# A change to a kernel

A Trainium2 kernel in raw Bass. Each change is traced through the code before it is run; then its result is given, and at the end why.

## The inputs

From the reference program:

~~~python
kernel_name = 'mk_seq_postln_d2_jaxref_r4_0a384d'
~~~

The reference program's inputs, by name, type and shape:

~~~text
L0_attn_x: float32 [4, 2048, 256]
L0_attn_qkv_w: float32 [768, 256]
L0_attn_out_w: float32 [256, 256]
L0_attn_hex_w: float32 [6, 256]
L0_attn_hamming_lambda_logit: float32 []
L0_attn_q6_w: float32 [6, 256]
L0_attn_transforms: float32 [7, 6, 6]
L0_attn_transform_weights: float32 [16, 7]
L0_attn_scale_logit: float32 []
L0_attn_sips_alpha: float32 [1]
L0_attn_sips_beta: float32 [1]
L0_ffn_kernel: float32 [256, 256]
L0_ffn_bias: float32 [256]
L0_ffn_a: float32 [256, 16]
L0_ffn_b: float32 [16, 256]
L1_attn_Wq: float32 [256, 256]
L1_attn_Wk: float32 [256, 256]
L1_attn_Wv: float32 [256, 256]
L1_attn_Wo: float32 [256, 256]
L1_ffn_W_r: float32 [256, 256]
L1_ffn_W_k: float32 [256, 256]
L1_ffn_W_v: float32 [256, 256]
L1_ffn_mu_r: float32 [256]
L1_ffn_mu_k: float32 [256]
~~~

## The kernel

This version passes the check below. Parts that the changes do not touch are left out, as marked.

~~~python
from contextlib import ExitStack
import concourse.bass as bass
from concourse import mybir
F32 = mybir.dt.float32
BF16 = mybir.dt.bfloat16
I32 = mybir.dt.int32
ACT = mybir.ActivationFunctionType
ALU = mybir.AluOpType
AX = mybir.AxisListType
B, T, D = 4, 2048, 256
H, HD = 16, 16
P = 128
DC = D // P
TG = 512
GB = T // TG
TT = TG // P
KB = T // P
CB = TG // P
HQ = 4
NHQ = H // HQ
# ... lines 21 to 27 left out
KEEP = 3.0e38
# ... lines 29 to 31 left out
def wait(eng, sem, value, passed, apart=False):
    eng.wait_ge(sem, value)
    if apart or eng.engine in APART:
        eng.sem_inc(passed, 1)
# ... lines 36 to 41 left out
    def done(self, ins):
        ins.then_inc(self.sem, self.unit)
    def wait(self, eng, item, apart=False):
        wait(eng, self.sem, (item + (1 + self.CREDIT)) * self.unit, self.passed, apart)
# ... lines 46 to 51 left out
    def done(self, ins, slot):
        ins.then_inc(self.sems[slot], 16)
    def wait(self, eng, slot, use):
        wait(eng, self.sems[slot], (use + 2) * self.unit, self.passed)
# ... lines 56 to 64 left out
class Phase:
# ... lines 66 to 77 left out
    def count(self, name, unit=1):
        return Count(self.sem(name), self.passed, unit)
    def stores(self, name, slots, n=1):
        return Stores([self.sem(f"{name}{i}") for i in range(slots)], self.passed, n)
def setup_phase(nc, kn, ins):
    with ExitStack() as ctx:
        ph = Phase(nc, ctx, "setup")
        loaded, done, exps, pe_done, pool_done = (ph.sem(n) for n in ("loaded", "done", "exps", "pe_done", "pool_done"))
# ... lines 86 to 94 left out
        sc = ph.sb("sc", [P, 8])
# ... lines 96 to 99 left out
        zero = ph.sb("zero", [P, T], BF16)
        zeroed = ph.sem("zeroed")
        block = ctx.enter_context(nc.Block())
        @block.sync
        def _(sp):
# ... lines 105 to 110 left out
            sp.dma_start(sc[:, 0:4], ins["scalars"]).then_inc(loaded, 16)
            sp.wait_ge(zeroed, 1)
            n = 0
            for part in range(3):
                for half in range(B * H // 32):
                    sp.dma_start(kn["shift_d"][part, half * 32:half * 32 + 32, :], zero[0:32, :]).then_inc(zeroed, 16)
# ... lines 117 to 119 left out
        def _(pool):
            pool.memset(zero[:], 0.0).then_inc(zeroed, 1)
# ... lines 122 to 124 left out
        def _(act):
            act.wait_ge(loaded, 16 * 9)
            act.activation(sc[:, 4:6], sc[:, 0:2], ACT.Exp, scale=-1.0).then_inc(exps, 1)
# ... lines 128 to 134 left out
        def _(dve):
# ... lines 136 to 139 left out
            dve.tensor_tensor(tw[:], tw[:], mx[:].unsqueeze(2).to_broadcast([NF, H, 7]), ALU.subtract).then_inc(exps, 1)
# ... lines 141 to 145 left out
            ch.link(dve, dve.tensor_scalar(sc[:, 4:6], sc[:, 4:6], 1.0, None, ALU.add))
            ch.link(dve, dve.reciprocal(sc[:, 6:8], sc[:, 4:6]))
            ch.link(dve, dve.tensor_scalar(sc[:, 6:7], sc[:, 6:7], 0.5, None, ALU.mult))
            ch.link(dve, dve.tensor_scalar(sc[:, 7:8], sc[:, 7:8], 1.0 / 3.0, None, ALU.mult))
            ch.link(dve, dve.tensor_copy(kn["alpha"][:], sc[:, 2:3]))
            ch.link(dve, dve.reciprocal(kn["rbeta"][:], sc[:, 3:4]))
            ch.link(dve, dve.tensor_reduce(sm[:], tw[:], AX.X, ALU.add))
            ch.link(dve, dve.reciprocal(sm[:], sm[:]))
            ch.link(dve, dve.tensor_tensor(tw[:], tw[:], sm[:].unsqueeze(2).to_broadcast([NF, H, 7]), ALU.mult))
            for h in range(H):
                ch.link(dve, dve.tensor_tensor(prod[:, h], tr[:], tw[:, h:h + 1, :].to_broadcast([NF, 6, 7]), ALU.mult))
            ch.link(dve, dve.tensor_reduce(mh[:], prod[:], AX.X, ALU.add))
            for h in range(H):
                ch.link(dve, dve.tensor_scalar(kn["C"][:, h, 0:6], kn["ident"][0:NF, 0:6], sc[0:NF, 6:7], None, ALU.mult))
            ch.link(dve, dve.tensor_scalar(kn["C"][:, :, 6:12], mh[:], sc[0:NF, 7:8], None, ALU.mult))
# ... lines 161 to 165 left out
            ch.link(dve, dve.tensor_reduce(bnd[:, 0:1], kn["ps"][:, 0, 0:H], AX.X, ALU.max))
# ... lines 167 to 172 left out
            m, s0, rest = wmax[:, 1:2], scale[:, 0:1], scale[:, 1:2]
            ch.link(dve, dve.tensor_scalar(s0, m, 1.0 / 7.0, None, ALU.mult))
            ch.link(dve, dve.scalar_tensor_tensor(rest, s0, -8.0, m, ALU.mult, ALU.add))
            ch.link(dve, dve.tensor_tensor(rest, rest, s0, ALU.add))
            ch.link(dve, dve.scalar_tensor_tensor(s0, rest, 1.0 / 7.0, s0, ALU.mult, ALU.add))
            ch.link(dve, dve.reciprocal(rest, s0))
            wf = w[:].rearrange("p c n -> p (c n)")
            ch.link(dve, dve.tensor_scalar(wf, wf, rest, None, ALU.mult))
# ... lines 181 to 184 left out
def project_phase(nc, kn, layer, w, x_d, NB=B):
# ... lines 186 to 188 left out
    NTB = GB * NTL
    N, NG = NB * NTB, NB * GB
    R = 4
    RP = 8 if rope else NTL
# ... lines 193 to 197 left out
    with ExitStack() as ctx:
        ph = Phase(nc, ctx, f"proj{layer}")
        w_in, x_in = ph.sem("w_in"), [ph.sem(f"x_in{i}") for i in range(GB)]
        ones_set = ph.sem("ones_set")
        xt_ps, xt_sb = ph.count("xt_ps"), ph.count("xt_sb")
        prj = ph.count("prj")
        hi, rest, mid, low = (ph.count(n) for n in ("hi", "rest", "mid", "low"))
        parts_out = [ph.sem(f"parts_out{i}") for i in range(RP)]
        v_ps, v_sb = ph.count("v_ps"), ph.count("v_sb")
        v_out = ph.stores("v_out", 2, NHQ)
        feat = ph.count("feat")
        mul, rot = ph.count("mul"), ph.count("rot")
        sq, norm, nmax = (ph.count(n) for n in ("sq", "norm", "nmax"))
# ... lines 211 to 215 left out
        rem = ph.sb("rem", [P, R, TG])
        vs = ph.sb("vs", [P, 2, TT, H, VW])
        if rope:
            xs = ph.sb("xs", [P, GB, TT, D])
            qcos, qsin = (ph.sb(n, [P, R, TG]) for n in ("qcos", "qsin"))
            cos_s, sin_s = ph.sb("cos", [P, T]), ph.sb("sin", [P, T])
            sqr = ph.sb("sqr", [P, R, TG], BF16)
# ... lines 223 to 227 left out
        ps = kn["ps"]
        block = ctx.enter_context(nc.Block())
        def tile_of(J):
            G, j = divmod(J, NTL)
            kind, m = tiles[j]
            return G, G // GB, G % GB, j, kind, m, rows_of[kind], J % R, J % RP
# ... lines 234 to 244 left out
        def _(sp):
# ... lines 246 to 256 left out
            for J in range(N):
                G, b, gq, j, kind, m, n, r, rp = tile_of(J)
                low.wait(sp, J)
# ... lines 260 to 281 left out
            for J in range(N - RP, N):
# ... lines 283 to 286 left out
        def _(pool):
            for c in (low, rot):
                c.start(pool)
            for s in range(N + L_LOW):
                if rope and s < N:
# ... lines 292 to 294 left out
                if s >= L_LOW:
                    G, b, gq, j, kind, m, n, r, rp = tile_of(s - L_LOW)
                    mid.wait(pool, s - L_LOW)
                    low.done(pool.tensor_tensor(parts[0:n, rp, 2], rem[0:n, r], parts[0:n, rp, 1], ALU.subtract))
# ... lines 299 to 302 left out
        def _(act):
            for c in (xt_sb, hi, v_sb, feat, sq):
# ... lines 305 to 324 left out
            for s in range(N + L_HI):
                if rope and 1 <= s <= N:
                    others(*divmod(s - 1, NTL))
                if s >= L_HI:
# ... lines 329 to 331 left out
                    if rope:
                        rot.wait(act, J)
                        hi.done(act.activation(parts[0:n, rp, 0], qcos[0:n, r], ACT.Copy))
                        norm.wait(act, (J - R) // 2)
                        sq.done(act.activation(sqr[:, r], qcos[:, r], ACT.Square))
                    elif kind == "g":
# ... lines 338 to 340 left out
                        hi.done(act.activation(parts[0:n, rp, 0], f12[:, G % 2], ACT.Copy))
                    else:
                        prj.wait(act, J)
                        hi.done(act.activation(parts[0:n, rp, 0], ps[0:n, PRJ0 + r], ACT.Copy))
# ... lines 345 to 347 left out
        def _(pe):
# ... lines 349 to 361 left out
            for s in range(N + L_NORM):
                if s < N:
# ... lines 364 to 368 left out
                    elif j == 0:
                        pe.wait_ge(x_in[gq], 16 * (b + 1))
                    if rope:
                        mul.wait(pe, J - R + 1 - m)
                    else:
                        rest.wait(pe, J - R)
# ... lines 375 to 391 left out
                if rope and s >= L_NORM and s % 2 == 1:
# ... lines 393 to 395 left out
                    for m in range(2):
                        mm = pe.matmul(ps[:, NORM], kn["headsum"][:], sqr[:, (s - L_NORM + m) % R], start=m == 0, stop=m == 1)
                    norm.done(mm)
        @block.vector
        def _(dve):
            for c in (rest, mid, mul, nmax):
# ... lines 402 to 405 left out
            for s in range(N + max(L_MID, L_NORM + 1)):
                if rope and s < N and s % 2 == 1:
# ... lines 408 to 410 left out
                    for J in (s - 1, s):
                        r, other = J % R, (J ^ 1) % R
                        hi.wait(dve, J - R)
                        rest.wait(dve, J - R)
                        sq.wait(dve, J - R)
                        dve.tensor_tensor(qcos[:, r], ps[:, PRJ0 + r], cos_s[:, cols], ALU.mult)
                        mul.done(dve.tensor_tensor(qsin[:, r], ps[:, PRJ0 + other], sin_s[:, cols], ALU.mult))
                if L_REST <= s < N + L_REST:
                    J = s - L_REST
                    G, b, gq, j, kind, m, n, r, rp = tile_of(J)
                    hi.wait(dve, J)
                    low.wait(dve, J - R)
                    src = qcos[:, r] if rope else f12[:, G % 2] if kind == "g" else ps[0:n, PRJ0 + r]
                    rest.done(dve.tensor_tensor(rem[0:n, r], src, parts[0:n, rp, 0], ALU.subtract))
                if L_MID <= s < N + L_MID:
                    J = s - L_MID
                    G, b, gq, j, kind, m, n, r, rp = tile_of(J)
                    rest.wait(dve, J)
                    mid.done(dve.tensor_copy(parts[0:n, rp, 1], rem[0:n, r]))
# ... lines 430 to 434 left out
            if rope:
                nmax.wait(dve, N // 2 - 1)
# ... lines 437 to 443 left out
def load_stacks(eng, kn, layer, b, quad, c, st, sem, by_head=False):
    n = 0
    def load(stack, name, per, first, shared=False):
        nonlocal n
        wide = HQ * per
        at = b * (GB * per) + c * per if shared else b * (GB * NHQ * wide) + c * (NHQ * wide) + quad * wide
        for part in range(NPART):
# ... lines 451 to 453 left out
            src = src[:, bass.ds(at, per if shared else wide), :]
            for h in range(HQ if by_head and not shared else 1):
                if shared:
                    rows, dst = src.rearrange("s r t -> r s t"), into
                elif by_head:
# ... lines 459 to 461 left out
                if first:
                    rows = rows.to_broadcast([per, n_s, rows.shape[-1]])
# ... lines 464 to 471 left out
def even_steps():
    steps = []
    for g in range(GB):
        d = g * CB
        for kb in range(d):
            steps.append(([(g, kb, 0, 0, TG)], []))
            if kb == 0 and g % 2 == 1:
                steps.append(([(g - 1, d - 2, 2 * P, 0, 2 * P), (g, d + 2, 2 * P, 2 * P, 2 * P)], [0, 2 * P]))
        steps.append(([(g, d, 0, 0, TG)], [0]))
        steps.append(([(g, d + 3, 3 * P, 0, P), (g, d + 1, P, P, 3 * P)], [0, P]))
    return steps
def attend_phase(nc, kn, layer, w=None):
    steps = even_steps()
    NST = len(steps)
    ends = [[g for g in range(GB) if max(i for i, (ps_, _) in enumerate(steps) if any(p[0] == g for p in ps_)) == s] for s in range(NST)]
    kept_at = [sum(1 for _, m in steps[:s] if m) for s in range(NST)]
    N_SET = B * NHQ
    N = N_SET * NST
    NG = N_SET * GB
    ND = sum(1 for _, m in steps if m)
    R = 4
    LAG = 2
    QU, KU = 3, 6
    QK0, E0, O0 = 0, 4, 6
    tiles = [("g", 0), ("q", 0), ("q", 1), ("k", 0), ("k", 1), ("f", 0), ("f", 1)]
    NTL = len(tiles)
    kinds = tiles + [("v", 0), ("v", 1)]
    NU = len(kinds)
    NX = (B - 1) * GB if layer == 0 else 0
    plan = ["9a 9b", "12a 12b 12b 13a", "13b 14a 14b 15a", "15b 16a 16b 19a", "24a 24b 24b 25a", "25b 26a", "26b 27a", "27b 28a 28b 29a", "29b 30a 30b 31a"]
    slots = {}
    for u, places in enumerate(plan):
        places = places.split()
        for i, p in enumerate(places):
            slots.setdefault(p, []).append((u, i, i == len(places) - 1))
    bank_of = {u: O0 + (1 if 1 <= u <= 3 else 0) for u in range(NU)}
    behind = {0: 0, 1: 1, 4: 2}
    ahead = {2: 0, 3: 3, 0: 8}
    def pieces(S, place):
        it, s = divmod(S, NST)
        return [(it * NU + u, i, last) for u, i, last in slots.get(f"{s}{place}", [])] if 0 <= it < NX else []
    def unit_at(S):
        ended = [j for j, i, last in pieces(S, "a") + pieces(S, "b") if last]
        return ended[0] if ended else None
    def unit(j):
        X, u = divmod(j, NU)
        kind, m = kinds[u]
        return X, kind, m, X * NTL + u, {"q": P, "k": P, "f": 96, "g": NF, "v": P}[kind], bank_of[u]
    SR, FR = (QROWS, FROWS + 3) if layer == 0 else (QROWS + 3, 0)
    with ExitStack() as ctx:
        ph = Phase(nc, ctx, f"att{layer}")
        ones_in = ph.sem("ones_in")
        stacks_in = [ph.sem(f"stacks_in{u}") for u in range(QU)]
        qk = ph.count("qk")
        th = ph.count("th")
        ex = ph.count("ex")
        sc = ph.count("sc")
        pr = ph.count("pr")
        kept = ph.count("kept")
        pv = ph.count("pv")
        o_tr, o_rc, o_mul, o_n = (ph.count(n) for n in ("o_tr", "o_rc", "o_mul", "o_n"))
        padded = ph.sem("padded")
        o_out = ph.stores("o_out", 2, HQ)
        q_s = ph.sb("q", [SR, QU, HQ, TG], BF16)
        k_s = ph.sb("k", [SR, KU, HQ, TG], BF16)
        v_s = ph.sb("v", [P, KU, CB, HQ * VW])
        if layer == 0:
            f_s = ph.sb("f", [FR, QU, HQ, TG], BF16)
            g_s = ph.sb("g", [FR, KU, TG], BF16)
            tanh_s = ph.sb("tanh", [P, 2, HQ, TG])
        prob = ph.sb("prob", [P, R, HQ, TG])
        NTB = TG // VW
        ot_s, oq_s = (ph.sb(n, [P, 2, NTB, VW]) for n in ("ot", "oq"))
        rc_s = ph.sb("rc", [P, 2, NTB])
        on_s = ph.sb("on", [P, 2, TG])
        if layer == 0:
            w_in, x_in, ones_set = ph.sem("w_in"), [ph.sem(f"x_in{u}") for u in range(2)], ph.sem("ones_set")
            bg_ps, bg_ev = ph.count("bg_ps"), ph.count("bg_ev")
            hi, rest, mid, low = (ph.count(n) for n in ("hi", "rest", "mid", "low"))
            parts_out, v_out = ph.stores("parts_out", 2), ph.stores("v_out", 2, NHQ)
            wq_s, wk_s, wv_s = (ph.sb(n, [P, DC, D]) for n in ("wq", "wk", "wv"))
            w12_s = ph.sb("w12", [P, DC, NF])
            xt_s = ph.sb("xt", [P, 2, DC, TG])
            f12 = ph.sb("f12", [NF, 2, TG])
            raw = ph.sb("raw", [P, 2, TG])
            rem = ph.sb("rem", [P, TG])
            parts = ph.sb("parts", [P, 2, 3, TG], BF16)
            vs = ph.sb("vs", [P, 2, 2, H, VW])
        ps = kn["ps"]
        N_LOAD = NPART * (4 if layer == 0 else 2) + 2
        block = ctx.enter_context(nc.Block())
        def at(S):
            it, s = divmod(S, NST)
            return (it, s) + steps[s]
        def blocks(t, masked):
            first, step = masked[0], masked[1] - masked[0] if len(masked) > 1 else P
            return t[..., first:first + step * len(masked)].rearrange("... (m n) -> ... m n", n=step)[..., 0:P]
        @block.sync
        def _(sp):
            def load(n):
                it, c = divmod(n, GB)
                qu, ku, sem = n % QU, n % KU, stacks_in[n % QU]
                st = {"q": q_s[:, qu], "k": k_s[:, ku]}
                if layer == 0:
                    st.update(f=f_s[:, qu], g=g_s[:, ku])
                done = load_stacks(sp, kn, layer, it // NHQ, it % NHQ, c, st, sem)
                shift = st["f"][FROWS:FROWS + 3] if layer == 0 else st["q"][QROWS:QROWS + 3]
                sp.dma_start(shift, kn["shift_d"][:, it * HQ:(it + 1) * HQ, c * TG:(c + 1) * TG]).then_inc(sem, 16)
                sp.dma_start(v_s[:, ku], kn["v_d"][it, :, c * CB:(c + 1) * CB, :]).then_inc(sem, 16)
                assert done + 2 == N_LOAD
            def load_x(X):
                b, gq = X // GB + 1, X % GB
                sp.dma_start(xt_s[:, X % 2], w["xt"][:, :, b * T + gq * TG:b * T + (gq + 1) * TG]).then_inc(x_in[X % 2], 16)
            def store_unit(j):
                X, kind, m, tile, n, bank = unit(j)
                b, gq = X // GB + 1, X % GB
                if kind == "v":
                    bg_ev.wait(sp, j)
                    for q in range(NHQ):
                        at_kb = gq * CB + 2 * m
                        v_out.done(sp.dma_start(kn["v_d"][b * NHQ + q, :, at_kb:at_kb + 2, :],
                                                vs[:, m, :, q * HQ:(q + 1) * HQ, :].rearrange("p t h n -> p t (h n)")), m)
                    if m == 1 and X + 2 < NX:
                        load_x(X + 2)
                else:
                    low.wait(sp, tile)
# ... lines 598 to 605 left out
            def store_o(n):
                it, g = divmod(n, GB)
                o_n.wait(sp, n)
# ... lines 609 to 612 left out
            if layer == 0:
                parts_out.start(sp)
                v_out.start(sp)
                sp.dma_start(g_s[FROWS:FROWS + 3], kn["ones_d"][:, 0:KU * TG].rearrange("p (u t) -> p u t", u=KU)).then_inc(ones_in, 16)
            else:
                sp.dma_start(k_s[QROWS:QROWS + 3], kn["ones_d"][:, 0:KU * HQ * TG].rearrange("p (u h t) -> p u h t", u=KU, h=HQ)).then_inc(ones_in, 16)
            for n in range(QU):
# ... lines 620 to 625 left out
            for S in range(N + 8):
                if 4 <= S < N + 4:
                    it, s, *_ = at(S - 4)
                    for g in ends[s]:
                        n = it * GB + g
                        if n + QU < NG:
                            o_tr.wait(sp, n)
                            b = (n + QU) // (GB * NHQ)
                            if layer == 0 and b > 0 and (n + QU) // GB % NHQ == 0:
                                projected((b - 1) * GB + (n + QU) % GB)
                            load(n + QU)
                if 5 <= S < N + 5 and unit_at(S - 5) is not None:
                    store_unit(unit_at(S - 5))
                if 7 <= S < N + 7:
                    it, s, *_ = at(S - 7)
                    for g in ends[s]:
                        store_o(it * GB + g)
            for u in range(2):
                o_out.wait(sp, u, NG // 2 - 1)
        @block.tensor
        def _(pe):
            for c in (qk, ex, pv) + ((bg_ps,) if layer == 0 else ()):
                c.start(pe)
            pe.wait_ge(ones_in, 16)
            def project(j, i, done):
                X, kind, m, tile, n, bank = unit(j)
                if i == 0:
                    if j == 0:
                        pe.wait_ge(w_in, 64)
                    if kind == "g":
                        pe.wait_ge(x_in[X % 2], 16 * (X // 2 + 1))
                    bg_ev.wait(pe, j - 1)
                    if j % NU in behind:
                        o_tr.wait(pe, X * GB + behind[j % NU])
                half, c = divmod(i, DC)
                cols = slice(half * D, (half + 1) * D)
                if kind == "f":
                    cols = slice(i * D, (i + 1) * D)
                    mm = pe.matmul(ps[0:n, bank, cols], kn["Cq"][:].rearrange("p q e h -> p (q e h)")[:, m * n:(m + 1) * n], f12[:, X % 2, cols], start=True, stop=True)
                elif kind == "g":
                    mm = pe.matmul(ps[0:n, bank], w12_s[:, c, :], xt_s[:, X % 2, c], start=c == 0, stop=c == DC - 1)
                elif kind == "v":
                    at_t = slice((2 * m + half) * P, (2 * m + half + 1) * P)
                    mm = pe.matmul(ps[:, bank, cols], xt_s[:, X % 2, c, at_t], wv_s[:, c, :], start=c == 0, stop=c == DC - 1)
                else:
                    lhs = (wq_s if kind == "q" else wk_s)[:, c, m * P:(m + 1) * P]
                    mm = pe.matmul(ps[0:n, bank, cols], lhs, xt_s[:, X % 2, c, cols], start=c == 0, stop=c == DC - 1)
                if done:
                    bg_ps.done(mm)
            def pieces_at(S, place):
                for j, i, last in pieces(S, place):
                    project(j, i, last)
            def scores(S, pair):
                it, _, pieces, _ = at(S)
                if pieces[0][1] == 0 and pair == 0:
                    n = it * GB + pieces[0][0]
                    pe.wait_ge(stacks_in[n % QU], (n // QU + 1) * (16 * N_LOAD))
                if layer == 1:
                    pr.wait(pe, 2 * S + pair - 3)
                elif pair == 0:
                    th.wait(pe, S - 1)
                for h in (2 * pair, 2 * pair + 1):
                    bank = QK0 + (h if layer == 0 else 2 * ((2 * S + pair) % 3) + h % 2)
                    for g, kb, q0, col, w in pieces:
                        n, c = it * GB + g, it * GB + kb // CB
                        keys = k_s[:, c % KU, h, (kb % CB) * P:(kb % CB + 1) * P]
                        mm = pe.matmul(ps[:, bank, col:col + w], keys, q_s[:, n % QU, h, q0:q0 + w], start=True, stop=True)
# ... lines 693 to 709 stand in the diff
                else:
                    pr.wait(pe, S * 2 + 1)
                for g, kb, q0, col, w in pieces:
                    n, c = it * GB + g, it * GB + kb // CB
                    if kb == 0:
                        o_tr.wait(pe, n - 2)
                        X = it - 1 if g == 0 else it
                        if g in ahead and 0 <= X < NX:
                            bg_ev.wait(pe, X * NU + ahead[g])
                    for h in range(HQ):
                        mm = pe.matmul(ps[VW * h:VW * (h + 1), O0 + n % 2, q0:q0 + w], v_s[:, c % KU, kb % CB, h * VW:(h + 1) * VW], prob[:, S % R, h, col:col + w], start=kb == 0, stop=g in ends[s] and (g, kb) == [p[:2] for p in pieces if p[0] == g][-1])
                pv.done(mm)
            scores(0, 0)
            scores(0, 1)
            for S in range(N + LAG):
                if layer == 1 and S + 1 < N:
                    scores(S + 1, 0)
                if S >= LAG:
                    weigh(S - LAG)
                if layer == 0 and S < N:
                    extra(S, 0)
                    extra(S, 1)
                    pieces_at(S, "a")
                    if S + 1 < N:
                        scores(S + 1, 0)
                if S + 1 < N:
                    scores(S + 1, 1)
                if layer == 0 and S < N:
                    extra(S, 2)
                    pieces_at(S, "b")
                    extra(S, 3)
        @block.scalar
        def _(act):
            for c in (th, pr):
                c.start(act)
            def feature(j):
                X, kind, m, tile, n, bank = unit(j)
                if kind == "g":
                    bg_ps.wait(act, j)
                    if X >= 2:
                        low.wait(act, tile - 2 * NTL)
                    bg_ev.done(act.activation(f12[:, X % 2], ps[0:NF, bank], ACT.Tanh))
            for S in range(N + 1):
                if S < N:
                    if layer == 0:
                        qk.wait(act, S)
                        sc.wait(act, (S - 2) * HQ + HQ - 1)
                        th.done(act.activation(tanh_s[:, S % 2], ps[:, QK0:QK0 + HQ], ACT.Tanh, scale=kn["rbeta"][:, 0:1]))
                    else:
                        for pair in range(2):
                            qk.wait(act, S * 2 + pair)
                            bank = QK0 + 2 * ((2 * S + pair) % 3)
                            pv.wait(act, S - R)
                            pr.done(act.activation(prob[:, S % R, 2 * pair:2 * pair + 2], ps[:, bank:bank + 2], ACT.Exp, scale=float(HD) ** -0.5))
                if S > 0 and unit_at(S - 1) is not None:
                    feature(unit_at(S - 1))
                if S > 0 and layer == 0:
                    sc.wait(act, (S - 1) * HQ + HQ - 1)
# ... lines 768 to 774 stand in the diff
            if layer == 0:
                dve.memset(vs[:], 1.0).then_inc(ones_set, 1)
                dve.wait_ge(ones_set, 1)
            def evict(j):
                X, kind, m, tile, n, bank = unit(j)
                if kind == "v":
                    bg_ps.wait(dve, j)
                    v_out.wait(dve, m, X - 1)
                    bg_ev.done(dve.tensor_copy(vs[:, m, :, :, 0:HD], ps[:, bank].rearrange("p (t h d) -> p t h d", t=2, h=H)))
                elif kind != "g":
                    bg_ps.wait(dve, j)
                    low.wait(dve, tile - 2)
                    bg_ev.done(dve.tensor_copy(raw[0:n, tile % 2], ps[0:n, bank]))
            def normalise(due, count):
                for S, G, part in due[:count]:
                    v = G % 2
                    if part == 0:
                        pv.wait(dve, S)
                        o_mul.wait(dve, G - 2)
                        o_tr.done(dve.transpose(ot_s[:, v].rearrange("p b n -> p (b n)"), ps[:, O0 + v]))
                    elif part == 1:
                        o_tr.wait(dve, G)
                        o_rc.done(dve.reciprocal(rc_s[:, v], ot_s[:, v, :, HD]))
                    elif part == 2:
                        o_rc.wait(dve, G)
                        o_n.wait(dve, G - 2)
                        o_mul.done(dve.tensor_tensor(oq_s[:, v, :, 0:HD], ot_s[:, v, :, 0:HD], rc_s[:, v].unsqueeze(2).to_broadcast([P, NTB, HD]), ALU.mult))
                    else:
                        o_mul.wait(dve, G)
                        o_out.wait(dve, v, G // 2 - 1)
                        o_n.done(dve.transpose(on_s[:, v], oq_s[:, v].rearrange("p b n -> p (b n)")))
                del due[:count]
            def diagonal(S):
                masked = at(S)[3]
                for pair in range(2):
                    pr.wait(dve, S * 2 + pair)
                    block = blocks(prob[:, S % R, 2 * pair:2 * pair + 2], masked)
                    kept.done(dve.tensor_tensor(block, block, kn["keep"][:].unsqueeze(1).unsqueeze(1).to_broadcast([P, 2, len(masked), P]), ALU.min))
            def sums(S, due):
                pv.wait(dve, S - R)
                for h in range(HQ):
                    if h == 0 and unit_at(S) is not None:
                        evict(unit_at(S))
                    if h == 2:
                        normalise(due, 1)
                    th.wait(dve, S)
                    ex.wait(dve, S * HQ + h)
                    sc.done(dve.scalar_tensor_tensor(prob[:, S % R, h], tanh_s[:, S % 2, h], kn["alpha"][:, 0:1],
                                                     ps[:, E0 + h % 2], ALU.mult, ALU.add))
            due = []
            for S in range(N + LAG + 1):
                if S > LAG:
                    it, s, *_ = at(S - LAG - 1)
                    due += [(S - LAG - 1, it * GB + g, part) for g in ends[s] for part in range(4)]
                if S < N and layer == 0:
                    sums(S, due)
                else:
                    if S < N and at(S)[3]:
                        diagonal(S)
                    normalise(due, len(due))
            assert not due
# ... lines 836 to 847 stand in the diff
                    parts_out.wait(pool, u, tile // 2 - 1)
                    hi.done(pool.tensor_copy(parts[0:n, u, 0], src))
                    hi.wait(pool, tile)
                    low.wait(pool, tile - 1)
                    rest.done(pool.tensor_tensor(rem[0:n], src, parts[0:n, u, 0], ALU.subtract))
                    rest.wait(pool, tile)
# ... lines 854 to 859 stand in the diff
        ph = Phase(nc, ctx, f"max{layer}")
        stacks_in, qk, th, sc, mx, nm, tp, out = (ph.sem(n) for n in ("stacks_in", "qk", "th", "sc", "mx", "nm", "tp", "out"))
        st = {"q": ph.sb("q", [SR, HQ, T], BF16), "k": ph.sb("k", [SR, HQ, T], BF16)}
        if layer == 0:
            st["f"], st["g"] = ph.sb("f", [FR, HQ, T], BF16), ph.sb("g", [FR, T], BF16)
        tanh_s = ph.sb("tanh", [P, TG])
        score = ph.sb("score", [P, TG])
        cmax = ph.sb("cmax", [P, GB])
        nmax = ph.sb("nmax", [P, HQ * KB])
        parts = ph.sb("parts", [HQ * KB, 3, P], BF16)
        rem = ph.sb("rem", [HQ * KB, P])
        flag = ph.sb("flag", [P, 1], I32)
        flagged = ph.sem("flagged")
        tiles = [("g", 0), ("q", 0), ("q", 1), ("k", 0), ("k", 1), ("f", 0), ("f", 1)] if layer == 0 else []
        NTL = len(tiles)
        NTB = GB * NTL
        rows_of = {"q": P, "k": P, "f": 96, "g": NF}
        if layer == 0:
            w_in, x_in, tile_ps, feat, split, tile_out = (ph.sem(n) for n in ("w_in", "x_in", "tile_ps", "feat", "split", "tile_out"))
            wq_s, wk_s = (ph.sb(n, [P, DC, D]) for n in ("wq", "wk"))
            w12_s, f12 = ph.sb("w12", [P, DC, NF]), ph.sb("f12", [NF, TG])
            xt_s = ph.sb("xt", [P, DC, TG])
            tparts = ph.sb("tparts", [P, 3, TG], BF16)
            trem = ph.sb("trem", [P, TG])
        ps = kn["ps"]
        N_LOAD = GB * NPART * (HQ * 3 + 1 if layer == 0 else HQ * 2)
        chunks = [(h, qb, c, min(TG, (qb + 1) * P - c * TG)) for h in range(HQ) for qb in range(KB) for c in range(qb // (TG // P) + 1)]
        NCH = len(chunks)
        NQB = HQ * KB
        with nc.Block() as block:
            @block.vector
            def _(dve):
                dve.tensor_copy(flag[:], kn["wide"][:, layer:layer + 1]).then_inc(flagged, 1)
                dve.wait_ge(flagged, 1)
        block = ctx.enter_context(nc.Block())
        @block.sync
        def _(sp):
            wide = sp.value_load(flag[0:1, 0:1], min_val=0, max_val=1)
            with sp.If(wide == 1):
                if layer == 0:
                    for name, t in (("wq", wq_s), ("wk", wk_s), ("w12", w12_s)):
                        sp.dma_start(t[:], w[name]).then_inc(w_in, 16)
                    with sp.Fori(0, B - 1) as b:
                        for gq in range(GB):
                            J0 = b * NTB + gq * NTL
                            wait(sp, split, J0 * 4 + 1, ph.passed)
                            sp.dma_start(xt_s[:], w["xt"][:, :, bass.ds((b + 1) * T + gq * TG, TG)]).then_inc(x_in, 16)
                            for t, (kind, m) in enumerate(tiles):
                                n, per = rows_of[kind], {"g": NF, "f": H * NF}.get(kind, D)
                                row = (b + 1) * (GB * per) + gq * per + m * n
                                wait(sp, split, (J0 + t) * 4 + 5, ph.passed)
                                sp.dma_start(kn[f"{kind}_d"][:, bass.ds(row, n), :].rearrange("k r t -> r k t"), tparts[0:n]).then_inc(tile_out, 16)
# ... lines 912 to 924 left out
        def _(pe):
            wide = pe.value_load(flag[0:1, 0:1], min_val=0, max_val=1)
            with pe.If(wide == 1):
                if layer == 0:
                    pe.wait_ge(w_in, 48)
                    with pe.Fori(0, B - 1) as b:
                        for gq in range(GB):
                            pe.wait_ge(x_in, (b * GB + gq + 1) * 16)
                            for t, (kind, m) in enumerate(tiles):
                                n, J = rows_of[kind], b * NTB + gq * NTL + t
                                pe.wait_ge(split, J * 4 + 1)
# ... lines 936 to 942 left out
                with pe.Fori(0, B * NHQ) as it:
                    pe.wait_ge(stacks_in, (it + 1) * (16 * N_LOAD))
                    for n, (h, qb, c, w) in enumerate(chunks):
                        pe.wait_ge(mx, it * NCH + n + 1)
                        diag = c == qb // (TG // P)
                        if layer == 1:
                            mm = pe.matmul(ps[:, 0, 0:w], st["q"][:, h, qb * P:(qb + 1) * P], st["k"][:, h, c * TG:c * TG + w], start=True, stop=not diag)
                            if diag:
                                mm = pe.matmul(ps[:, 0, w - P:w], kn["identb"][:], kn["mask_qk"][:], start=False, stop=True)
                        else:
                            pe.matmul(ps[:, 1, 0:w], st["f"][:, h, qb * P:(qb + 1) * P], st["g"][:, c * TG:c * TG + w], start=True, stop=not diag)
                            if diag:
                                pe.matmul(ps[:, 1, w - P:w], kn["identb"][:], kn["mask_qk"][:], start=False, stop=True)
# ... lines 956 to 977 left out
        def _(dve):
            wide = dve.value_load(flag[0:1, 0:1], min_val=0, max_val=1)
            with dve.If(wide == 1):
                if layer == 0:
                    dve.sem_inc(split, 1)
                    dve.sem_inc(tile_out, 16)
                    with dve.Fori(0, B - 1) as b:
                        for gq in range(GB):
                            for t, (kind, m) in enumerate(tiles):
# ... lines 987 to 992 left out
                                dve.tensor_copy(tparts[0:n, 0], src).then_inc(split, 1)
                                dve.wait_ge(split, J * 4 + 2)
                                dve.tensor_tensor(trem[0:n], src, tparts[0:n, 0], ALU.subtract).then_inc(split, 1)
                                dve.wait_ge(split, J * 4 + 3)
                                dve.tensor_copy(tparts[0:n, 1], trem[0:n]).then_inc(split, 1)
                                dve.wait_ge(split, J * 4 + 4)
                                dve.tensor_tensor(tparts[0:n, 2], trem[0:n], tparts[0:n, 1], ALU.subtract).then_inc(split, 1)
                dve.sem_inc(mx, 1)
                dve.sem_inc(nm, 1)
                with dve.Fori(0, B * NHQ) as it:
                    n_row = 0
                    for n, (h, qb, c, w) in enumerate(chunks):
                        if layer == 0:
                            dve.wait_ge(th, it * NCH + n + 1)
                            dve.scalar_tensor_tensor(score[:, 0:w], tanh_s[:, 0:w], kn["alpha"][:, 0:1], ps[:, 1, 0:w], ALU.mult, ALU.add).then_inc(sc, 1)
                            dve.wait_ge(sc, it * (NCH + NQB) + n_row + n + 1)
# ... lines 1009 to 1014 left out
                        if c == qb // (TG // P):
                            row = h * KB + qb
                            dve.tensor_reduce(nmax[:, row:row + 1], cmax[:, 0:c + 1], AX.X, ALU.max).then_inc(sc, 1)
                            n_row += 1
                            dve.wait_ge(sc, it * ((NCH if layer == 0 else 0) + NQB) + n_row + (n + 1 if layer == 0 else 0))
# ... lines 1020 to 1030 left out
class Norm:
    def __init__(self, ph, name, slots=2):
# ... lines 1033 to 1038 left out
        self.stats, self.agg, self.root, self.inv, self.shift, self.out = (
            ph.count(f"{name}_{n}") for n in ("stats", "agg", "root", "inv", "shift", "out"))
    def start(self, dve=None, act=None):
        for eng, counts in ((dve, (self.stats, self.agg, self.inv, self.shift, self.out)), (act, (self.root,))):
            if eng is not None:
# ... lines 1044 to 1051 left out
        self.stats.wait(dve, g, apart=True)
# ... lines 1053 to 1073 left out
def over_groups(eng, order, do):
    ahead = 3
    for at in range(B * GB + ahead):
        for step in order:
            g = at - int(step[0])
            if 0 <= g < B * GB:
                do(step[1:], g // GB, g % GB, g)
def middle_phase(nc, kn, w, x_d, out_d):
    NG, N = B * GB, 4 * B * GB
    QU, R, RP = 3, 4, 8
    Y, XT, PRJ, VB, NORM = 0, 2, 4, 6, 7
    with ExitStack() as ctx:
        ph = Phase(nc, ctx, "mid")
        wo_in, ab_in, bias_in, qkv_in, cs_in = (ph.sem(n) for n in ("wo_in", "ab_in", "bias_in", "qkv_in", "cs_in"))
        o_in, x_in = [ph.sem(f"o_in{i}") for i in range(QU)], [ph.sem(f"x_in{i}") for i in range(QU)]
        ab_ps, w_ffn, ones_set, fold, flag = (ph.sem(n) for n in ("ab_ps", "w_ffn", "ones_set", "fold", "flag"))
        y1, r1, y2, r2, xb = (ph.count(n) for n in ("y1", "r1", "y2", "r2", "xb"))
        t1_ps, t1_sb, t2_ps, t2_sb = (ph.count(n) for n in ("t1_ps", "t1_sb", "t2_ps", "t2_sb"))
        prj, mul, rot, hi, rest, mid, low, sq = (ph.count(n) for n in ("prj", "mul", "rot", "hi", "rest", "mid", "low", "sq"))
        norm, nmax, v_ps, v_sb = (ph.count(n) for n in ("norm", "nmax", "v_ps", "v_sb"))
# ... lines 1094 to 1099 left out
        o_s, xs = ph.sb("o", [P, QU, DC, TG]), ph.sb("x", [P, QU, TT, D])
        rr, x1, x1b, rr2, x2 = (ph.sb(n, [P, 2, TT, D]) for n in ("rr", "x1", "x1b", "rr2", "x2"))
        xt1, xt2 = ph.sb("xt1", [P, 2, DC, TG]), ph.sb("xt2", [P, 2, DC, TG])
        qcos, qsin, rem = (ph.sb(n, [P, R, TG]) for n in ("qcos", "qsin", "rem"))
        parts = ph.sb("parts", [P, RP, 3, TG], BF16)
        sqr = ph.sb("sqr", [P, R, TG], BF16)
        vs = ph.sb("vs", [P, 2, TT, H, VW])
        nrm, top = ph.sb("nrm", [P, 2, NG]), ph.sb("top", [P, 8])
        ps = kn["ps"]
        block = ctx.enter_context(nc.Block())
# ... lines 1110 to 1119 left out
        def _(sp):
            def load(g):
                b, gq = divmod(g, GB)
                sp.dma_start(o_s[:, g % QU], kn["o_d"][b * D:(b + 1) * D, gq * TG:(gq + 1) * TG].rearrange("(c p) t -> p c t", p=P)).then_inc(o_in[g % QU], 16)
                sp.dma_start(xs[:, g % QU], rows(x_d, g)).then_inc(x_in[g % QU], 16)
            def store(J):
                g, (kind, m) = J // 4, (("q", 0), ("q", 1), ("k", 0), ("k", 1))[J % 4]
                low.wait(sp, J)
# ... lines 1128 to 1163 left out
            for J in range(N - RP, N):
# ... lines 1165 to 1169 left out
        def _(pe):
# ... lines 1171 to 1193 left out
            def norms(g, which):
# ... lines 1195 to 1197 left out
                for m in range(2):
                    mm = pe.matmul(ps[:, NORM], kn["headsum"][:], sqr[:, (pair * 2 + m) % R], start=m == 0, stop=m == 1)
                norm.done(mm)
            pe.wait_ge(wo_in, 16)
            for i in range(NG + 3):
# ... lines 1203 to 1209 left out
                if has(i):
                    pe.wait_ge(o_in[i % QU], 16 * (i // QU + 1))
                    for half in range(2):
                        r2.wait(pe, (i - 1) * 2 + half)
                        y1.done(token_rows(Y + half, o_s[:, i % QU], wo, half))
# ... lines 1215 to 1242 left out
        def _(act):
            for c in (t1_sb, t2_sb, hi, mid, sq, v_sb):
# ... lines 1245 to 1247 left out
            def high(J):
                stored(act, J - RP)
                rot.wait(act, J)
                hi.done(act.activation(parts[:, J % RP, 0], qcos[:, J % R], ACT.Copy))
            def squares(J):
                norm.wait(act, (J - R) // 2)
                sq.done(act.activation(sqr[:, J % R], qcos[:, J % R], ACT.Square))
            def middle(J):
                rest.wait(act, J)
                mid.done(act.activation(parts[:, J % RP, 1], rem[:, J % R], ACT.Copy))
# ... lines 1258 to 1310 left out
        def _(dve):
            for c in (r1, r2, mul, rest, nmax):
# ... lines 1313 to 1316 left out
            def turn(J):
                g, r, m = J // 4, J % R, J % 2
                cols = slice(g % GB * TG, (g % GB + 1) * TG)
                prj.wait(dve, J // 2 * 2 + 1)
                hi.wait(dve, J - R)
                rest.wait(dve, J - R)
                sq.wait(dve, J - R)
                rot.wait(dve, J - R)
                dve.tensor_tensor(qcos[:, r], ps[:, PRJ + m], cos_s[:, cols], ALU.mult)
                mul.done(dve.tensor_tensor(qsin[:, r], ps[:, PRJ + 1 - m], sin_s[:, cols], ALU.mult))
            def remainder(J):
                hi.wait(dve, J)
                low.wait(dve, J - R)
                rest.done(dve.tensor_tensor(rem[:, J % R], qcos[:, J % R], parts[:, J % RP, 0], ALU.subtract))
# ... lines 1331 to 1333 left out
            for i in range(NG + 3):
# ... lines 1335 to 1359 left out
                if has(i):
                    v = i % 2
                    dve.wait_ge(x_in[i % QU], 16 * (i // QU + 1))
                    for half in range(2):
                        y1.wait(dve, i * 2 + half)
                        r1.done(dve.tensor_tensor(rr[:, v, halves(half)], ps[:, Y + half].rearrange("p (t d) -> p t d", t=2), xs[:, i % QU, halves(half)], ALU.add))
# ... lines 1366 to 1385 left out
        def _(pool):
            for c in (rot, low, xb):
                c.start(pool)
            def rotate(J):
                mul.wait(pool, J)
                rot.done(pool.tensor_tensor(qcos[:, J % R], qcos[:, J % R], qsin[:, J % R], ALU.subtract if J % 2 == 0 else ALU.add))
            def lowest(J):
                mid.wait(pool, J)
                low.done(pool.tensor_tensor(parts[:, J % RP, 2], rem[:, J % R], parts[:, J % RP, 1], ALU.subtract))
# ... lines 1395 to 1416 left out
def post1_phase(nc, kn, w, x_d, out_d):
    NG, QU = B * GB, 4
    Y1, XT0, RB, KV = 0, 2, 4, 6
    with ExitStack() as ctx:
        ph = Phase(nc, ctx, "post1")
        wo_in, mu_in, w_in = ph.sem("wo_in"), ph.sem("mu_in"), ph.sem("w_in")
        o_in, x_in = [ph.sem(f"o_in{i}") for i in range(QU)], [ph.sem(f"x_in{i}") for i in range(QU)]
        y1, r1 = ph.count("y1"), ph.count("r1")
        xt_ps, xt_sb, edge = ph.count("xt_ps"), ph.count("xt_sb"), ph.count("edge")
        pr_, pk_, mr_, mk_ = (ph.count(n) for n in ("pr", "pk", "mr", "mk"))
        k_ps, k_re, k_sq = (ph.count(n) for n in ("k_ps", "k_re", "k_sq"))
        r_ps, r_sg, v_ps, rv, r2 = (ph.count(n) for n in ("r_ps", "r_sg", "v_ps", "rv", "r2"))
# ... lines 1429 to 1433 left out
        o_s, xs = ph.sb("o", [P, QU, DC, TG]), ph.sb("x", [P, QU, TT, D])
        rr = ph.sb("rr", [P, 2, TT, D])
        x3 = ph.sb("x3", [P, QU, TT, D])
# ... lines 1437 to 1444 left out
        ps = kn["ps"]
        block = ctx.enter_context(nc.Block())
# ... lines 1447 to 1453 left out
        def _(sp):
            def load(g):
                b, gq = divmod(g, GB)
                sp.dma_start(o_s[:, g % QU], kn["o_d"][b * D:(b + 1) * D, gq * TG:(gq + 1) * TG].rearrange("(c p) t -> p c t", p=P)).then_inc(o_in[g % QU], 16)
                sp.dma_start(xs[:, g % QU], rows(x_d, g)).then_inc(x_in[g % QU], 16)
# ... lines 1459 to 1476 left out
        def _(pe):
# ... lines 1478 to 1485 left out
            for i in range(NG + 1):
                g, u = i - 1, (i - 1) % 2
                if has(i):
                    pe.wait_ge(o_in[i % QU], 16 * (i // QU + 1))
                    for half in range(2):
                        r1.wait(pe, (i - 1) * 2 + half)
                        y1.done(token_rows(Y1 + half, o_s[:, i % QU], wo, half))
# ... lines 1493 to 1508 left out
                if has(i):
                    n1.out.wait(pe, i)
                    for c in range(DC):
                        xt_sb.wait(pe, (i - 1) * DC + c)
                        for t in range(TT):
                            mm = pe.transpose(ps[:, XT0 + c, t * P:(t + 1) * P], x3[:, i % QU, t, c * P:(c + 1) * P], kn["ident"][:])
                        xt_ps.done(mm)
        @block.scalar
        def _(act):
# ... lines 1518 to 1521 left out
            for i in range(NG + 4):
# ... lines 1523 to 1532 left out
                if has(i):
                    n1.take_root(act, i, i % 2, kn["eps"][:, 0:1])
                    r2.wait(act, (i - QU) * 2 + 1)
                    n1.apply_act(act, i, i % 2, lambda t: x3[:, i % QU, t], lambda t: rr[:, i % 2, t])
# ... lines 1537 to 1549 left out
        def _(dve):
# ... lines 1551 to 1562 left out
            for i in range(NG + 4):
# ... lines 1564 to 1585 left out
                if has(i):
                    u = i % 2
                    dve.wait_ge(x_in[i % QU], 16 * (i // QU + 1))
                    for half in range(2):
                        y1.wait(dve, i * 2 + half)
                        r1.done(dve.tensor_tensor(rr[:, u, two(half)], ps[:, Y1 + half].rearrange("p (t d) -> p t d", t=2), xs[:, i % QU, two(half)], ALU.add))
                    n1.take(dve, i, u, lambda t: rr[:, u, t], lambda t: r1.wait(dve, i * 2 + t // 2))
                if has(f):
                    for half in range(2):
                        rv.wait(dve, f * 2 + half)
                        r2.done(dve.tensor_tensor(rr2[:, f % 2, two(half)], rr2[:, f % 2, two(half)], x3[:, f % QU, two(half)], ALU.add))
# ... lines 1597 to 1601 left out
        def _(pool):
# ... lines 1603 to 1605 left out
            for i in range(NG + 1):
                g = i - 1
                if not has(g):
                    continue
# ... lines 1610 to 1619 left out
def two_blocks(nc, a, out):
    with ExitStack() as ctx:
# ... lines 1622 to 1625 left out
        kn = {
            "ps": ctx.enter_context(nc.psum_tensor("ps", [P, 8, TG], F32)),
            "ident": sb("ident", [P, P]), "ones": sb("ones", [P, P]),
            "keep": sb("keep", [P, P]), "identb": sb("identb", [P, P], BF16), "headsum": sb("headsum", [P, P], BF16),
            "mask_kq": sb("mask_kq", [P, P], BF16), "mask_qk": sb("mask_qk", [P, P], BF16),
# ... lines 1631 to 1640 left out
        with nc.Block() as block:
            @block.sync
            def _(sp):
                for i, name in enumerate(("ident", "ones", "keep")):
                    sp.dma_start(kn[name][:], a["consts"][i]).then_inc(const_in, 16)
                for i, name in enumerate(("identb", "headsum", "mask_kq", "mask_qk")):
# ... lines 1647 to 1655 left out
        project_phase(nc, kn, 0, w0, None, NB=1)
# ... lines 1657 to 1664 left out
def kernel(**inputs):
# ... lines 1666 to 1673 left out
    keep = _np.where(r[:, None] > r[None, :], 0.0, KEEP).astype(_np.float32)
# ... lines 1675 to 1689 left out
    arrays = {
        "consts": _np.stack([eye, _np.ones((P, P), _np.float32), keep]),
# ... lines 1692 to 1714 left out
~~~

## The check

Each version is built for the chip and then run in the instruction-level simulator with its race detector on. The run must end, and the outputs must be finite and agree with the reference within bounds. A version can fail by a data race, a semaphore race, a deadlock, NaN or inf, wrong values, a read of memory that it has not written, or a refusal by the build. The simulator fills memory that was never written with NaN and refuses most reads of bytes that still belong to an earlier tile.

## Change 1, to the kernel above

~~~diff
--- before.py
+++ after.py
@@ -693,17 +693,17 @@
                 if layer == 1 or pair == 1:
                     qk.done(mm)
             def extra(S, h):
-                it, _, pieces, masked = at(S)
+                it, _, pieces, _ = at(S)
                 sc.wait(pe, S * HQ + h - 2)
                 for g, kb, q0, col, w in pieces:
                     n, c = it * GB + g, it * GB + kb // CB
-                    mm = pe.matmul(ps[:, E0 + h % 2, col:col + w], g_s[:, c % KU, (kb % CB) * P:(kb % CB + 1) * P], f_s[:, n % QU, h, q0:q0 + w], start=True, stop=not masked)
-                    if masked:
-                        mm = pe.matmul(ps[:, E0 + h % 2, col:col + P], kn["identb"][:], kn["mask_kq"][:], start=False, stop=True)
+                    mm = pe.matmul(ps[:, E0 + h % 2, col:col + w], g_s[:, c % KU, (kb % CB) * P:(kb % CB + 1) * P], f_s[:, n % QU, h, q0:q0 + w], start=True, stop=True)
                 ex.done(mm)
             def weigh(S):
                 it, s, pieces, masked = at(S)
-                if layer == 0:
+                if masked and layer == 0:
+                    kept.wait(pe, it * ND + kept_at[s])
+                elif layer == 0:
                     pr.wait(pe, S)
                 elif masked:
                     kept.wait(pe, (it * ND + kept_at[s]) * 2 + 1)
@@ -768,7 +768,7 @@
                     pr.done(act.activation(prob[:, (S - 1) % R], prob[:, (S - 1) % R], ACT.Exp))
         @block.vector
         def _(dve):
-            for c in (sc, o_tr, o_rc, o_mul, o_n, kept) + ((bg_ev,) if layer == 0 else ()):
+            for c in (sc, o_tr, o_rc, o_mul, o_n) + ((bg_ev,) if layer == 0 else (kept,)):
                 c.start(dve)
             dve.memset(oq_s[:], 0.0).then_inc(padded, 1)
             dve.wait_ge(padded, 1)
@@ -836,12 +836,17 @@
         if layer == 0:
             @block.gpsimd
             def _(pool):
-                for c in (hi, rest, mid, low):
+                for c in (hi, rest, mid, low, kept):
                     c.start(pool)
-                for j in range(NX * NU):
+                zero = pool.to_reg(0.0)
+                def hide(S):
+                    pr.wait(pool, S)
+                    block = blocks(prob[:, S % R], at(S)[3])
+                    kept.done(pool.affine_select(block, block, [[0, HQ], [0, len(at(S)[3])], [1, P]], ALU.is_ge, zero, base=0, channel_multiplier=-1))
+                def split(j):
                     X, kind, m, tile, n, bank = unit(j)
                     if kind == "v":
-                        continue
+                        return
                     u = tile % 2
                     src = f12[:, X % 2] if kind == "g" else raw[0:n, u]
                     bg_ev.wait(pool, j)
@@ -854,6 +859,11 @@
                     mid.done(pool.tensor_copy(parts[0:n, u, 1], rem[0:n]))
                     mid.wait(pool, tile)
                     low.done(pool.tensor_tensor(parts[0:n, u, 2], rem[0:n], parts[0:n, u, 1], ALU.subtract))
+                for S in range(N + 1):
+                    if S > 0 and at(S - 1)[3]:
+                        hide(S - 1)
+                    if S > 0 and unit_at(S - 1) is not None:
+                        split(unit_at(S - 1))
 def row_max_phase(nc, kn, layer, w=None):
     SR, FR = QROWS, FROWS
     with ExitStack() as ctx:
~~~

### Trace

1. The diff, hunk by hunk.
- `extra`: drops the second matmul (`identb` × `mask_kq`) into bank `E0 + h % 2`; the remaining matmul gets `stop=True`.
- `weigh`: in layer 0 a masked step waits on `kept`, item `it * ND + kept_at[s]`; other layer 0 steps keep `pr.wait(pe, S)`. The layer 1 branches stand.
- Vector start list: `kept` is started there only in layer 1.
- Pool block: `kept` is started, `zero = pool.to_reg(0.0)`, new `hide(S)` running `affine_select` in place on `prob[:, S % R]`; the old loop body becomes `split(j)` with `return`.
- Pool loop: over S from 0 to N, with `hide(S-1)` and then `split(unit_at(S-1))`.

2. The step table, needed for everything else. `even_steps` gives 2 steps for g=0, 4+1+2=7 for g=1, 8+2=10 for g=2 and 12+1+2=15 for g=3, so NST=34. Masked steps: 0, 1, 3, 7, 8, 17, 18, 20, 32, 33, so ND=10. Groups end at 3, 8, 20 and 33. N=16·34=544, NX=12.

3. `extra`: does losing the mask matmul leave a bank half written? Step 3 has pieces at columns 0:256 and 256:512, each with `start=True, stop=True`. The second start clears the bank's written bits but not data, as the Trainium skill's PSUM page states, and no later matmul accumulates onto the first piece. Every column 0:512 is written once. `mm` is the last matmul, so `ex.done(mm)` follows in-order completion. Nothing is lost but the mask itself.

4. Does `affine_select` mask the same triangle? The pattern `[[0, HQ], [0, m], [1, P]]` with `channel_multiplier=-1` gives q − p, kept where ≥ 0. Partition p is the key (the lhs is `g_s` or `k_s`), the last index the query. The layer 1 array is `keep = where(r[:, None] > r[None, :], 0.0, KEEP)`: zero where key > query. These agree, the diagonal included.

5. Are the right columns selected? `prob[:, S % R]` is [128, 4, 512].
- Masked `[0]` (step 0): first 0, step P, giving [128, 4, 1, 128].
- `[0, P]` (step 1): columns 0:256 split by 128. Piece `(0, 3, 3P, 0, P)` has key block 3 against query block 3 at column 0; `(0, 1, P, P, 3P)` has key 1 against query 1 at column P.
- `[0, 2P]` (step 3): step 256, keeping 0:128 of each half. Piece `(0, 2, 2P, 0, 2P)` and piece `(1, 6, 2P, 2P, 2P)` have their diagonals at columns 0 and 256.

The pattern counts 4, m, 128 match the operand shape in all three. The deleted matmul covered `col:col + P` for each piece, the same set.

6. Legality. `prob` is SBUF fp32, so GpSimd may read and write it; no PSUM operand enters `hide`. The operand has partition plus three free dimensions, and dim 0 steps one partition. The fill comes from a register made from 0.0; the Trainium skill does not say how a float fill register is encoded, and 0.0 has an all-zero pattern in fp32. No printed line makes it illegal.

7. `prob` ordering. ACT writes `prob[:, (S-1) % R]` and does `pr.done`. `hide(S)` does `pr.wait(pool, S)`, rewrites and does `kept.done`. PE waits `kept` and reads. Can PE read unmasked columns before exp? `kept` for S follows `pr` for S, which covers all four heads and all 512 columns. Can Vector overwrite the slot under Pool? `sums(S+4)` waits `pv` item S; `pv(S)` comes after `weigh(S)`, which waited `kept(S)`. The chain closes. The GPSIMD page warns that its cores do not synchronise between Pool instructions, but each element is read and written in its own partition, and the next instruction in `split` touches other buffers.

8. `kept` numbers. `kept_at` counts masked steps before s: step 0 gives item 0, step 1 gives 1, step 3 gives 2, step 33 gives 9. For it=1, step 0 is item 10. Pool's eleventh `kept.done` is for S=34, that same step. Last: it=15, s=33 gives item 159, and Pool performs 160. One engine increments; PE alone waits, in rising order. In layer 0 Pool starts it, in layer 1 Vector does. The code of `start` is left out, but one start per layer is kept.

9. Does the new Pool loop run every unit once? By `plan`, units end at steps 9, 13, 15, 19, 25, 26, 27, 29, 31: nine distinct steps, so `ended[0]` drops none. For it 0 to 11 that is 108 = NX·NU, in rising j. At S=544 `at(543)` is the last legal step. `return` for "v" skips only `split`. Counts of `hi`, `rest`, `mid` and `low` are unchanged.

10. Can Pool now block a `hide` behind a `split` whose wait needs that `hide`? The tile units are g 9, q0 13, q1 15, k0 19, k1 25, f0 26, f1 27; each `split` runs at Pool trip end+1.
- `split(q1)`, trip 16, waits `parts_out` of g, stored at SP trip 14. SP first passes loads up to step 10, hence `o_tr` of group 1, which needs `pv(8)` and so `kept(8)`: done at Pool trip 9.
- `split(k0)`, trip 20, waits for the store of q0 at SP trip 18, with loads up to step 14: again `kept(8)`. `hide(20)` comes after it, at trip 21, and is not needed.
- `split(k1)`, trip 26, waits for q1, stored at SP trip 20, loads up to 16.
- `split(f0)`, trip 27, waits for k0, SP trip 24, whose load waits `o_tr` of group 2: `pv(20)`, `kept(20)` done at trip 21.
- `split(f1)`, trip 28, waits for k1, SP trip 30; SP passes `store_o` of group 2 at trip 27, needing `o_n`. Vector does its four parts in `sums(23)` to `sums(26)`; `sums(26)` needs `pv(22)`, unmasked, and `low` of k0 from Pool trip 20.

11. The other direction: Vector's `evict` waits on `low`. `evict(f1)` at `sums(27)` needs `low` of k1, from Pool trip 26, whose last earlier `hide` is 20. `evict(k1)` at 25 needs q1, trip 16. For `split(j)`, `bg_ev` comes from `sums(end)` or ACT trip end+1; `sums(31)` needs `pv(27)`. `hide(S)` needs ACT trip S+1, which first needs `qk(S+1)`, issued in PE trip S before `weigh(S)` in trip S+2. No cycle. Across sets, `hide(32)` and `hide(33)` come after v units, which do not block Pool.

12. Values. Masked scores now go through exp unmasked. Could an infinity spread? The lines that form the shift and bound are left out; the shift belongs to a query row and the select replaces the element with 0 instead of multiplying it, so no masked value is weighed, but that the exp itself stays finite, as the check may require, rests on those left-out lines. The ones column of `v_s` sums the same zeros as before.

13. Weighing. The riskiest new access is Pool's in-place write of `prob[:, S % R]` between ACT's exp and PE's read; `kept.wait(pe, it * ND + kept_at[s])` closes it towards PE, and `pv.wait(dve, S - R)` towards Vector. The next risk, Pool's serial order, closed in steps 10 and 11. The residue is the register fill, the left-out shift and bound, and the left-out `Count.start`. The forecast is a pass.

Verdict before the run: it passes the check (chance of passing: 85 in 100).

### Result

The version passed the check. It also gave the right result on a Trainium2 chip.

## Why change 1 passed

A near version was refused by the build:

~~~text
AssertionError: tensor_tensor on nc.gpsimd: min with in0 dt.float32, in1 dt.float32 and out dt.float32 has no Pool-engine datapath: with a floating-point out the Pool engine runs only pow, or add, subtract and mult on floating-point inputs (neuron-cc: NCC_IBIR766 "the Pool engine only supports pow/add/subtract/mult for float TensorTensor", or NCC_IXCG966 / NCC_IXCG083 when in0 is a 32- or 64-bit integer); use nc.vector.tensor_tensor
  line 1676, in two_blocks: attend_phase(nc, kn, 0, w0)
  line 846, in attend_phase: @block.gpsimd
  line 872, in _: late_heads(S - 1)
[cut]
~~~

From that version to this one (the hunks that bear on the fault; 6 others are left out):

~~~diff
--- before.py
+++ after.py
@@ -846,10 +837,11 @@
             @block.gpsimd
             def _(pool):
-                for c in (hi, rest, mid, low, kept_late):
+                for c in (hi, rest, mid, low, kept):
                     c.start(pool)
-                def late_heads(S):
+                zero = pool.to_reg(0.0)
+                def hide(S):
                     pr.wait(pool, S)
-                    block = blocks(prob[:, S % R, 2:4], at(S)[3])
-                    kept_late.done(pool.tensor_tensor(block, block, kn["keep"][:].unsqueeze(1).unsqueeze(1).to_broadcast([P, 2, len(at(S)[3]), P]), ALU.min))
+                    block = blocks(prob[:, S % R], at(S)[3])
+                    kept.done(pool.affine_select(block, block, [[0, HQ], [0, len(at(S)[3])], [1, P]], ALU.is_ge, zero, base=0, channel_multiplier=-1))
                 def split(j):
                     X, kind, m, tile, n, bank = unit(j)
@@ -870,5 +862,5 @@
                 for S in range(N + 1):
                     if S > 0 and at(S - 1)[3]:
-                        late_heads(S - 1)
+                        hide(S - 1)
                     if S > 0 and unit_at(S - 1) is not None:
                         split(unit_at(S - 1))
~~~

The near version broke on the Pool engine's legal operations. It masked the late heads with `pool.tensor_tensor(block, block, kn["keep"][:]...` and `ALU.min`. The build refused it while tracing `late_heads(S - 1)`: with a floating-point output, Pool's `tensor_tensor` runs only pow, or add, subtract and mult on floating-point inputs. That rule comes from the message.

This version issues `pool.affine_select(block, block, [[0, HQ], [0, len(at(S)[3])], [1, P]], ALU.is_ge, zero, base=0, channel_multiplier=-1)`, which is not a `tensor_tensor`; the build accepted it and the chip result was right. The remaining Pool `tensor_tensor` calls in `split` use `ALU.subtract`, which the message allows. The `ALU.min` that stays, in `diagonal`, is on `dve`.

By the code, the select keeps query minus key ≥ 0 and puts zero elsewhere, the triangle of `keep`. `pr.wait(pool, S)` puts it after the exp, and `kept.wait(pe, it * ND + kept_at[s])` puts the weighing after it. How the near version would compute if built: not run.

The trace in hindsight. The forecast was right. Steps 4, 5, 7 and 8 carry the value and ordering argument; steps 10 and 11 close Pool's serial order. The recount agrees: 34 steps, 10 of them masked, 108 units, `kept` items 0 to 159, four Vector parts in `sums(23)` to `sums(26)`.

Step 6 was the thin one. It left the encoding of the fill open, passed the select on "No printed line makes it illegal" and did not test the comparison against Pool's own operations; the result settles both. Step 12 rested on the left-out score shift and steps 8 and 13 on the left-out `Count.start`; the pass shows that neither broke this run, on the check's inputs.

To carry over. When masking moves to the Pool engine, check the exact instruction, ALU operation and dtype against what that engine runs: a floating-point `tensor_tensor` with min is refused there, while the `affine_select` here was accepted and correct.
